# A change to a kernel

A Trainium2 kernel in Tile for eight cores. Each change is traced through the code before it is run; then its result is given, and at the end why.

## The inputs

From the reference program:

~~~python
kernel_name = 'mk_macaron_d1_jaxref_r8_874bb7'
~~~

The reference program's inputs, by name, type and shape, before any split over the cores:

~~~text
L0_attn_x: bfloat16 [4, 512, 128]
L0_attn_attn_W: bfloat16 [128, 256]
L0_attn_attn_b: bfloat16 [256]
L0_attn_freq_W: bfloat16 [256, 64]
L0_attn_freq_b: bfloat16 [64]
L0_attn_out_W: bfloat16 [128, 128]
L0_attn_out_b: bfloat16 [128]
L0_attn_proj_W: bfloat16 [128, 128]
L0_attn_proj_b: bfloat16 [128]
L0_attn_identity: bfloat16 [128]
L0_ffn_norm_weight: bfloat16 [128]
L0_ffn_router_w: bfloat16 [8, 128]
L0_ffn_router_b: bfloat16 [8]
L0_ffn_fc1_w: bfloat16 [8, 512, 128]
L0_ffn_fc1_b: bfloat16 [8, 512]
L0_ffn_fc2_w: bfloat16 [8, 128, 512]
L0_ffn_fc2_b: bfloat16 [8, 128]
~~~

## The kernel

This version passes the check below.

~~~python
import contextlib
import math
import concourse.bass as bass
from concourse import mybir
F32 = mybir.dt.float32
BF = mybir.dt.bfloat16
F16 = mybir.dt.float16
I32 = mybir.dt.int32
I16 = mybir.dt.int16
ALU = mybir.AluOpType
ACT = mybir.ActivationFunctionType
AX = mybir.AxisListType
ALL = [list(range(8))]
PASSES = 5
NWARM = 4
NJ = 16
NT1 = 17.0
TURN = 65536.0
SCALE = TURN / (2.0 * math.pi)
MAGIC = 12582912.0
def input_shard_spec():
    e8 = ("core_a", "core_b", "hbm")
    return {
        "L0_attn_x": (("core_a", "core_b"), None, None),
        "L0_ffn_fc1_w": (e8, None, None),
        "L0_ffn_fc1_b": (e8, None),
        "L0_ffn_fc2_w": (e8, None, None),
    }
def kernel(tc, ins, outs):
    nc = tc.nc
    x = ins["L0_attn_x"]
    V, S, G_, P = nc.vector, nc.scalar, nc.gpsimd, nc.tensor
    ET = mybir.EngineType
    LNEXP = "natural_log_exp_and_others"
    msched = contextlib.ExitStack()
    msched.enter_context(tc.manual_schedule(engines={ET.DVE, ET.PE, ET.Activation}))
    S.preload_act_table_set(LNEXP)
    with tc.sbuf_pool(name="sb", bufs=1) as sb:
        def T(name, shape, dt=F32):
            return sb.tile(shape, dt, name=name)
        def bcast(dst, src, pattern, stream, kind="repeat"):
            with tc.collective(replica_groups=ALL, shared_outs=[dst], sems=1, stream=stream) as cc:
                (recv,) = cc.sems
                inc = cc.remote_dma_broadcast_einops(dst, src, remote_sem=recv, **{kind: pattern})
                cc.wait_inc(recv, inc, acquire=[dst])
        def col(ap):
            return ap.rearrange("(p o) -> p o", o=1)
        f2b = T("f2b", [128, 128], BF)
        ones = T("ones", [128, 128], BF)
        V.memset(ones[:], 1.0)
        vpid = V.partition_id()
        par = V.snap(vpid % 2)
        V.memset(f2b[:], 0.0)
        grTs = {tag: T("grT" + tag, [128, 256], BF) for tag in "AB"}
        xa = T("xa", [128, 4, 128], BF)
        nc.sync.dma_start(out=xa[:], in_=x[0].rearrange("(p r) c -> p r c", r=4))
        wr8 = T("wr8", [8, 128], BF)
        S.dma_start(out=wr8[:], in_=ins["L0_ffn_router_w"][:, :])
        nw8 = T("nw8", [8, 128], BF)
        nc.sync.dma_start(out=nw8[:], in_=ins["L0_ffn_norm_weight"][:].partition_broadcast(8))
        nw = T("nw", [128, 1], BF)
        nc.sync.dma_start(out=nw[:], in_=col(ins["L0_ffn_norm_weight"][:]))
        f1w = T("f1w", [128, 4, 128], BF)
        S.dma_start(out=f1w[:], in_=ins["L0_ffn_fc1_w"][0].rearrange("(p k) h -> p k h", k=4))
        rb = T("rb", [128, 8], BF)
        nc.sync.dma_start(out=rb[:], in_=ins["L0_ffn_router_b"][:].partition_broadcast(128))
        f2w = T("f2w", [128, 512], BF)
        S.dma_start(out=f2w[:], in_=ins["L0_ffn_fc2_w"][0])
        aw = T("aw", [128, 256], BF)
        nc.sync.dma_start(out=aw[:], in_=ins["L0_attn_attn_W"][:, :])
        ow = T("ow", [128, 128], BF)
        nc.sync.dma_start(out=ow[:], in_=ins["L0_attn_out_W"][:, :])
        wf = T("wf", [128, 2, 64], BF)
        nc.sync.dma_start(out=wf[:], in_=ins["L0_attn_freq_W"][:, :].rearrange("(t c) f -> c t f", t=2))
        f1b = T("f1b", [128, 4], BF)
        nc.sync.dma_start(out=f1b[:], in_=ins["L0_ffn_fc1_b"][0].rearrange("(p k) -> p k", k=4))
        bq = T("bq", [128, 1], BF)
        nc.sync.dma_start(out=bq[:], in_=col(ins["L0_attn_attn_b"][0:128]))
        obc = T("obc", [128, 1], BF)
        nc.sync.dma_start(out=obc[:], in_=col(ins["L0_attn_out_b"][:]))
        idc = T("idc", [128, 1], BF)
        nc.sync.dma_start(out=idc[:], in_=col(ins["L0_attn_identity"][:]))
        fbr = T("fbr", [128, 64], BF)
        nc.sync.dma_start(out=fbr[:], in_=ins["L0_attn_freq_b"][:].partition_broadcast(128))
        nc.sync.dma_start(out=f2b[0:8], in_=ins["L0_ffn_fc2_b"][:, :])
        bv = T("bv", [128, 128], BF)
        nc.sync.dma_start(out=bv[:], in_=ins["L0_attn_attn_b"][128:256].partition_broadcast(128))
        obr = T("obr", [128, 128], BF)
        nc.sync.dma_start(out=obr[:], in_=ins["L0_attn_out_b"][:].partition_broadcast(128))
        pw = T("pw", [128, 128], BF)
        nc.sync.dma_start(out=pw[:], in_=ins["L0_attn_proj_W"][:, :])
        pbr = T("pbr", [128, 128], BF)
        nc.sync.dma_start(out=pbr[:], in_=ins["L0_attn_proj_b"][:].partition_broadcast(128))
        idb = T("idb", [128, 128], BF)
        G_.affine_select(out=idb[:], in_=ones[:], compare_op=ALU.is_equal, fill=0.0,
                         base=0, pattern=[[-1, 128]], channel_multiplier=1)
        id8 = T("id8", [8, 8])
        cen = T("cen", [128, 128], BF)
        nwf = T("nwf", [128, 1])
        f1bf = T("f1bf", [128, 4])
        eps10 = T("eps10", [128, 1])
        eps5 = T("eps5", [128, 1])
        on1 = ones[:]
        row1 = ones[0:1, :]
        wn8 = T("wn8", [8, 128])
        wsum = T("wsum", [8, 2])
        wc8 = T("wc8", [8, 128])
        class Banks:
            def __init__(self, name):
                self.pool = tc.psum_pool(name=name, bufs=1, reuse_waits="tile")
                self.ps = self.pool.__enter__()
            def r(self):
                return self.ps.tile([128, 512], F32, name="r", bufs=2)
            def tr(self, n=128):
                return self.r()[:, 0:n // 2].bitcast(BF)
            def one(self, name):
                return self.ps.tile([128, 512], F32, name=name)
            def close(self):
                self.pool.__exit__(None, None, None)
        B = Banks("psm")
        wrT = T("wrT", [128, 8])
        x0b = T("x0b", [128, 2, 128], BF)
        def stats(tag, xin, mul, eps, between=None, mid=None):
            st = T("st" + tag, [128, 2, 6])
            mv = T("mv" + tag, [128, 2, 2])
            bs = T("bs" + tag, [128, 2])
            rs = T("rs" + tag, [128, 2])
            if not between:
                for t in range(2):
                    V.bn_stats(out=st[:, t, :], in_=xin[t])
            for t in range(2):
                if between:
                    V.bn_stats(out=st[:, t, :], in_=xin[t])
                    if t:
                        mid(mv, rs)
                V.bn_aggr(out=mv[:, t, :], in_=st[:, t, :])
                if between and t:
                    between(t)
                S.activation(out=bs[:, t:t + 1], in_=mv[:, t, 1:2], func=ACT.Ln, scale=mul, bias=eps[:, 0:1])
                if between and not t:
                    between(t)
                S.activation(out=rs[:, t:t + 1], in_=bs[:, t:t + 1], func=ACT.Exp, scale=-0.5)
            return mv, rs
        def front(tag, xin, mv, rs, xt, lbank, tbank, early, wbank=None, keep=None, lbank2=None, xn=None):
            pk = T("pk" + tag, [128, 16])
            src = [lbank[:, 0:8], lbank[:, 8:16]]
            if xn is None:
                xn = T("xn" + tag, [128, 2, 128], BF)
            xall = [T("xall%d" % t + tag, [128, 8, 128], BF) for t in range(2)]
            xTb = [T("xTb%d" % t + tag, [128, 128], BF) for t in range(2)]
            pxn = [None, None]
            def norm(t):
                V.tensor_scalar(out=xn[:, t, :], in0=xin[t], scalar1=mv[:, t, 0:1],
                                scalar2=rs[:, t:t + 1], op0=ALU.subtract, op1=ALU.mult)
            def turn(t):
                pxn[t] = tbank(t)
                return P.transpose(pxn[t], xn[:, t, :], idb[:])
            def send(t):
                V.tensor_copy(xTb[t][:], pxn[t])
                bcast(xall[t][:], xTb[t][:], "R p f -> S p R f", "x%d" % t)
            def logits(t):
                return P.matmul(src[t], lhsT=xt[t], rhs=wrT[:], start=True, stop=True)
            lg = T("lg" + tag, [128, 2, 8])
            nmx = T("nmx" + tag, [128, 2])
            ex = T("ex" + tag, [128, 2, 8])
            sm = T("sm" + tag, [128, 2])
            rsm = T("rsm" + tag, [128, 2])
            p = T("p" + tag, [128, 8, 2])
            def logit(t):
                V.scalar_tensor_tensor(out=lg[:, t, :], in0=src[t], scalar=rs[:, t:t + 1], in1=rb[:],
                                       op0=ALU.mult, op1=ALU.add)
            if early:
                router()
                f1trans(0)
                norm(0)
                turn(0)
                V.tensor_copy(wrT[:], pr)
                V.tensor_copy(nwf[:], nw[:])
                send(0)
                norm(1)
                S.activation(out=e18[:], in_=q18[:], func=ACT.Exp)
                f1copy(0)
                logits(0)
                lastp = logits(1)
                f1trans(1)
                f1copy(1)
                turn(1)
                f2p = f2trans()
            else:
                wb = wbank
            if not early:
                logits(0)
                src[1] = lbank2()
                logits(1)
                turn(0)
                logit(0)
                send(0)
                lastp = warm(18, wb)
                keep()
            for t in range(0 if early else 1, 2):
                logit(t)
            if early:
                send(1)
            V.tensor_reduce(out=nmx[:], in_=lg[:], axis=AX.X, op=ALU.max, negate=True)
            if early:
                V.tensor_scalar(out=cen[:], in0=idb[:], scalar1=-1.0 / 128, scalar2=None, op0=ALU.add)
                V.tensor_copy(f2T[:].rearrange("p k f -> p (k f)"), f2p)
            else:
                norm(1)
                turn(1)
                warm(5, wb)
            for t in range(2):
                laste = S.activation(out=ex[:, t, :], in_=lg[:, t, :], func=ACT.Exp, bias=nmx[:, t:t + 1])
            V.tensor_reduce(out=sm[:], in_=ex[:], axis=AX.X, op=ALU.add)
            if not early:
                V.tensor_copy(xTb[1][:], pxn[1])
            V.reciprocal(out=rsm[:], in_=sm[:])
            lastv = V.tensor_tensor(out=p[:].rearrange("p e t -> p t e"), in0=ex[:],
                                    in1=rsm[:].unsqueeze(2).to_broadcast([128, 2, 8]), op=ALU.mult)
            bcast(pk[:].rearrange("p (r t) -> p r t", t=2), p[:], "R p S t -> S p R t", "z", "rearrange")
            if not early:
                bcast(xall[1][:], xTb[1][:], "R p f -> S p R f", "x1")
            return p, pk, xall, ex, (lastv, laste, lastp)
        x0s = [x0b[:, t, :] for t in range(2)]
        xtA = T("xtA", [128, 256])
        f1T = T("f1T", [128, 4, 128], BF)
        f2T = T("f2T", [128, 4, 128], BF)
        w3 = T("w3", [128, 384], BF)
        wqm = T("wqm", [128, 256], BF)
        wqf, wmf, wvc = wqm[:, 0:128], wqm[:, 128:256], w3[:, 256:384]
        bqf = T("bqf", [128, 128])
        rows = T("rows", [128, 3, 128], BF)
        brz, bru, brp = (rows[:, i, :] for i in range(3))
        idr = T("idr", [128, 128], BF)
        win = T("win", [128, 256], BF)
        wf2 = wf[:].rearrange("c t f -> c (t f)")
        i18 = T("i18", [128, 18])
        jp1 = i18[:, 1:17]
        q18 = T("q18", [128, 18])
        r18 = T("r18", [128, 18])
        e18 = T("e18", [128, 18])
        d17 = T("d17", [128, 17])
        dw = T("dw", [128, 16])
        def search(tag, pk, fill):
            bank = B.one("pc")
            pc = bank[:, 0:64]
            thr, lo, w, base = e18[:, 1:17], None, None, None
            for it in range(PASSES):
                def tl(name, n=1):
                    return T("%s%d" % (name, it) + tag, [128, n])
                mk = T("mk%d" % (it % 2) + tag, [128, 16, NJ], BF)
                V.tensor_tensor(out=mk[:], in0=pk[:].unsqueeze(2).to_broadcast([128, 16, NJ]),
                                in1=thr.unsqueeze(1).to_broadcast([128, 16, NJ]), op=ALU.is_ge)
                if it == 0 and tag == "A":
                    warm(8, bank[:, 128:256])
                for g in range(4):
                    P.matmul(pc, lhsT=on1, rhs=mk[:, 4 * g:4 * g + 4, :], start=(g == 0), stop=(g == 3))
                if 0 < it < PASSES - 1:
                    wq, base = tl("wq"), tl("base", NJ)
                    V.tensor_scalar(out=wq[:], in0=w[:], scalar1=1.0 / NT1, scalar2=None, op0=ALU.mult)
                    V.scalar_tensor_tensor(out=base[:], in0=jp1, scalar=wq[:, 0:1], in1=lo[:].to_broadcast([128, NJ]),
                                           op0=ALU.mult, op1=ALU.add)
                fill(it, bank[:, 64:])
                cn = tl("cn", NJ)
                V.tensor_reduce(out=cn[:], in_=pc.rearrange("p (i j) -> p j i", i=4), axis=AX.X, op=ALU.add)
                jk, nlo = tl("jk", NJ), tl("lo")
                if it == 0:
                    jk2, nw = tl("jk2", NJ), tl("w")
                    V.scalar_tensor_tensor(out=jk[:], in0=cn[:], scalar=256.0, in1=dw[:],
                                           op0=ALU.is_ge, op1=ALU.mult, accum_out=nw[:])
                    V.scalar_tensor_tensor(out=jk2[:], in0=cn[:], scalar=256.0, in1=d17[:, 0:16],
                                           op0=ALU.is_ge, op1=ALU.mult, accum_out=nlo[:])
                    nthr = tl("thr", NJ)
                    V.scalar_tensor_tensor(out=nthr[:], in0=jp1, scalar=nw[:, 0:1], in1=nlo[:].to_broadcast([128, NJ]),
                                           op0=ALU.mult, op1=ALU.add)
                    w = nw
                else:
                    n = tl("n")
                    V.tensor_scalar(out=jk[:], in0=cn[:], scalar1=256.0, scalar2=None, op0=ALU.is_ge,
                                    op1=ALU.add, accum_out=n[:])
                    if it < PASSES - 1:
                        nthr = tl("thr", NJ)
                        V.scalar_tensor_tensor(out=nthr[:], in0=w[:].to_broadcast([128, NJ]), scalar=n[:, 0:1],
                                               in1=base[:], op0=ALU.mult, op1=ALU.add)
                    V.scalar_tensor_tensor(out=nlo[:], in0=n[:], scalar=w[:, 0:1], in1=lo[:],
                                           op0=ALU.mult, op1=ALU.add)
                    if it < PASSES - 1:
                        w = wq
                lo, thr = nlo, nthr[:]
                yield
            gkf = T("gkf" + tag, [128, 16])
            V.scalar_tensor_tensor(out=gkf[:], in0=pk[:], scalar=lo[:, 0:1], in1=pk[:], op0=ALU.is_ge, op1=ALU.mult)
            gk = T("gk" + tag, [128, 16], BF)
            gki = V.tensor_copy(gk[:], gkf[:])
            gr = T("gr" + tag, [128, 8, 2], BF)
            bcast(gr[:], gk[:].rearrange("p (r t) -> p r t", t=2), "R p S t -> S p R t", "g", "rearrange")
            yield gkf, gr, gki
        def ffn(tag, xall, pk, fill):
            hTs = [T("hT%d" % t + tag, [128, 4, 1024], BF) for t in range(2)]
            pys = {}
            def fc1(n):
                t, k = n // 4, n % 4
                if n == 2:
                    hs = [B.r()[:] for hf in range(2)]
                else:
                    ph = B.ps.tile([128, 1024], F32, name="ph", bufs=2)
                    hs = [ph[:, hf * 512:(hf + 1) * 512] for hf in range(2)]
                for hf in range(2):
                    P.matmul(hs[hf], lhsT=f1T[:, k, :], rhs=xall[t][:, hf * 4:(hf + 1) * 4, :], start=True, stop=True)
                if n == 2:
                    for hf in range(2):
                        S.activation(out=hTs[t][:, k, hf * 512:(hf + 1) * 512], in_=hs[hf], func=ACT.Gelu,
                                     bias=f1bf[:, k:k + 1])
                else:
                    S.activation(out=hTs[t][:, k, :], in_=ph[:], func=ACT.Gelu, bias=f1bf[:, k:k + 1])
            pys = [[None, None], [None, None]]
            def fc2(t, k, gs=(0, 1)):
                for g in gs:
                    if k == 0:
                        if t == g:
                            pys[t][g] = B.r()[:]
                        elif t:
                            pys[t][g] = B.ps.tile([128, 1024], F32, name="ph", bufs=2)[:, 0:512]
                        else:
                            pys[t][g] = B.one("pw")[:]
                    for i in range(4):
                        r = 4 * g + i
                        P.matmul(pys[t][g][:, i * 128:(i + 1) * 128], lhsT=hTs[t][:, k, r * 128:(r + 1) * 128],
                                 rhs=f2T[:, k, :], start=(k == 0 and i == 0), stop=(k == 3 and i == 3))
            yes = [T("ye%d" % t + tag, [128, 8, 128], BF) for t in range(2)]
            yr = [T("yr%d" % t + tag, [128, 8, 128], BF) for t in range(2)]
            def quarter(t, g):
                return yes[t][:, 4 * g:4 * g + 4, :], pys[t][g].rearrange("p (r f) -> p r f", r=4)
            def gv(t, g):
                return gkf[:].rearrange("p (r t) -> p r t", t=2)[:, 4 * g:4 * g + 4, t]
            def send(t):
                bcast(yr[t][:], yes[t][:], "R p S f -> S p R f", "y%d" % t, "rearrange")
            if tag == "B":
                warm(4, B.one("pw"))
            def gaps(it, bank):
                if it < PASSES - 1:
                    fill(it, bank)
                else:
                    dst, src = quarter(0, 1)
                    V.tensor_copy(dst[:, 1:4], src[:, 1:4])
            sr = search(tag, pk, gaps)
            fc1(0)
            fc1(1)
            fc1(2)
            next(sr)
            fc1(3)
            fc2(0, 0, (1,))
            fc2(0, 1, (1,))
            next(sr)
            fc1(4)
            fc2(0, 0, (0,))
            fc2(0, 1, (0,))
            fc2(0, 2, (0,))
            next(sr)
            fc2(0, 2, (1,))
            fc1(5)
            fc2(0, 3, (0,))
            fc1(6)
            next(sr)
            fc2(0, 3, (1,))
            fc1(7)
            fc2(1, 0, (1,))
            fc2(1, 1, (1,))
            next(sr)
            for k in range(4):
                fc2(1, k, (0,))
            S.copy(*quarter(0, 0))
            dst, src = quarter(0, 1)
            S.copy(dst[:, 0], src[:, 0])
            fc2(1, 2, (1,))
            fc2(1, 3, (1,))
            gkf, gr, gki = next(sr)
            with tc.issue_after(gki.ins):
                send(0)
            dst, src = quarter(1, 0)
            for i in range(4):
                S.activation(out=dst[:, i, :], in_=src[:, i, :], func=ACT.Copy, scale=gv(1, 0)[:, i:i + 1])
            dst, src = quarter(1, 1)
            V.tensor_tensor(out=dst, in0=src, in1=gv(1, 1).unsqueeze(2).to_broadcast([128, 4, 128]), op=ALU.mult)
            send(1)
            warm(12, B.ps.tile([128, 1024], F32, name="ph", bufs=2))
            dg = T("dg" + tag, [128, 128, 5], BF)
            dga = T("dga" + tag, [128, 3, 128], BF)
            g0 = T("g0" + tag, [128, 5], BF)
            grT = grTs[tag]
            gsum = T("gsum" + tag, [128, 2])
            g2 = T("g2" + tag, [128, 2])
            rg = T("rg" + tag, [128, 2])
            g0f = T("g0f" + tag, [128, 3])
            S.copy(g0f[:], gr[:, 5:8, 0])
            for i in range(3):
                S.activation(out=dga[:, i, :], in_=idb[:], func=ACT.Copy, scale=g0f[:, i:i + 1])
            pg = B.tr(256)[0:8]
            for t in range(2):
                P.transpose(pg[:, t * 128:(t + 1) * 128], gr[:, :, t], idb[:])
            V.tensor_copy(g0[:], gr[:, 0:5, 0])
            V.tensor_tensor(out=dg[:], in0=i8[:], in1=g0[:].unsqueeze(1).to_broadcast([128, 128, 5]), op=ALU.mult)
            V.tensor_copy(grT[0:8], pg)
            V.tensor_reduce(out=gsum[:], in_=gr[:].rearrange("p e t -> p t e"), axis=AX.X, op=ALU.add)
            V.tensor_scalar(out=g2[:], in0=gsum[:], scalar1=1e-9, scalar2=2.0, op0=ALU.max, op1=ALU.mult)
            V.reciprocal(out=rg[:], in_=g2[:])
            fill(PASSES + 1)
            pos = [B.r()[:, 0:128] for t in range(2)]
            def combine(t):
                for e in range(8):
                    if t == 0 and e == 5:
                        for i in range(2):
                            P.matmul(pos[i], lhsT=grT[:, i * 128:(i + 1) * 128], rhs=f2b[:], start=(i == 1), stop=False)
                    w = idb[:] if t else (dg[:, :, e] if e < 5 else dga[:, e - 5, :])
                    P.matmul(pos[t], lhsT=w, rhs=yr[t][:, e, :], start=(e == 0 and t == 0), stop=(e == 7))
                return pos[t]
            return combine, rg
        def residual(out, po, rg, t, xin):
            V.scalar_tensor_tensor(out=out, in0=po, scalar=rg[:, t:t + 1], in1=xin, op0=ALU.mult, op1=ALU.add)
        def warm(n, bank):
            for _ in range(n):
                P.matmul(bank[:, 0:128], lhsT=on1, rhs=on1, start=True, stop=True)
        wb = B.ps.tile([128, 1024], F32, name="ph", bufs=2)
        warm(21, wb)
        V.memset(eps10[:], 1e-10)
        V.memset(eps5[:], 1e-5)
        G_.iota(i18[:], pattern=[[1, 18]], base=0, channel_multiplier=0, allow_small_or_imprecise_dtypes=True)
        G_.tensor_scalar(out=q18[:], in0=i18[:], scalar1=-1.0, scalar2=16.0, op0=ALU.mult, op1=ALU.add)
        G_.tensor_scalar(out=r18[:], in0=q18[:], scalar1=10.0, scalar2=0.0, op0=ALU.subtract, op1=ALU.max)
        G_.tensor_tensor(out=r18[:], in0=r18[:], in1=r18[:], op=ALU.mult)
        G_.tensor_scalar(out=r18[:], in0=r18[:], scalar1=-3.1, scalar2=None, op0=ALU.mult)
        G_.tensor_scalar(out=q18[:], in0=q18[:], scalar1=-0.5, scalar2=None, op0=ALU.mult)
        G_.tensor_tensor(out=q18[:], in0=q18[:], in1=r18[:], op=ALU.add)
        V.tensor_copy(x0b[:], xa[:].rearrange("p (k r) c -> p k r c", r=2)[:, :, bass.ds(par, 1), :]
                      .rearrange("p k o c -> p k (o c)"))
        pxt = B.tr(256)
        for t in range(2):
            P.transpose(pxt[:, t * 128:(t + 1) * 128], x0s[t], idb[:])
        warm(8, wb)
        pf1 = B.ps.tile([128, 1024], F32, name="ph", bufs=2)[:, 0:256].bitcast(BF)
        stA, mvA, bsA, rsA = T("stA", [128, 2, 6]), T("mvA", [128, 2, 2]), T("bsA", [128, 2]), T("rsA", [128, 2])
        def lnexp(t):
            S.activation(out=bsA[:, t:t + 1], in_=mvA[:, t, 1:2], func=ACT.Ln, scale=1.0 + 1e-5, bias=eps10[:, 0:1])
            S.activation(out=rsA[:, t:t + 1], in_=bsA[:, t:t + 1], func=ACT.Exp, scale=-0.5)
        V.bn_stats(out=stA[:, 0, :], in_=x0s[0])
        V.scalar_tensor_tensor(out=wn8[:], in0=wr8[:], scalar=1.0, in1=nw8[:], op0=ALU.mult, op1=ALU.mult,
                               accum_out=wsum[:, 0:1])
        V.bn_aggr(out=mvA[:, 0, :], in_=stA[:, 0, :])
        V.tensor_copy(id8[:], idb[0:8, 0:8])
        lnexp(0)
        V.tensor_scalar(out=wsum[:, 1:2], in0=wsum[:, 0:1], scalar1=1.0 / 128, scalar2=None, op0=ALU.mult)
        V.bn_stats(out=stA[:, 1, :], in_=x0s[1])
        V.tensor_scalar(out=wc8[:], in0=wn8[:], scalar1=wsum[:, 1:2], scalar2=None, op0=ALU.subtract)
        V.bn_aggr(out=mvA[:, 1, :], in_=stA[:, 1, :])
        S.copy(xtA[:], pxt)
        lnexp(1)
        pr = B.one("pc")[:, 0:8]
        def router():
            P.transpose(pr, wc8[:], id8[:])
        def f1trans(h):
            for k in (2 * h, 2 * h + 1):
                P.transpose(pf1[:, k * 128:(k + 1) * 128], f1w[:, k, :], idb[:])
        def f1copy(h):
            S.activation(out=f1T[:, 2 * h:2 * h + 2, :].rearrange("p k f -> p (k f)"), in_=pf1[:, h * 256:(h + 1) * 256], func=ACT.Copy, scale=nwf[:, 0:1])
        def f2trans():
            pt = B.tr(512)
            for k in range(4):
                P.transpose(pt[:, k * 128:(k + 1) * 128], f2w[:].rearrange("p (f k) -> p f k", k=4)[:, :, k], idb[:])
            return pt
        pA, pkA, xallA, exA, _ = front("A", x0s, mvA, rsA, [xtA[:, 0:128], xtA[:, 128:256]], B.one("pw"),
                                       lambda t: B.tr(), True)
        pair = vpid // 2
        src01 = [V.snap(9 - 9 * par + 2 * pair), V.snap(7 * par + 2 * pair + 1)]
        gdum = T("gdum", [128, 1])
        S.activation(out=gdum[:], in_=exA[:, 1, 0:1], func=ACT.Gelu)
        V.tensor_tensor(out=d17[:], in0=e18[:, 1:18], in1=e18[:, 0:17], op=ALU.subtract)
        V.tensor_copy(f1bf[:], f1b[:])
        V.tensor_tensor(out=dw[:], in0=d17[:, 1:17], in1=d17[:, 0:16], op=ALU.subtract)
        p3 = B.one("pw")
        P.matmul(p3[:, 0:128], lhsT=aw[:, 0:128], rhs=cen[:], start=True, stop=True)
        P.matmul(p3[:, 128:256], lhsT=ow[:], rhs=idb[:], start=True, stop=True)
        P.matmul(p3[:, 256:384], lhsT=cen[:], rhs=aw[:, 128:256], start=True, stop=True)
        V.tensor_scalar(out=dw[:], in0=dw[:], scalar1=1.001 / NT1, scalar2=None, op0=ALU.mult)
        V.tensor_copy(w3[:], p3[:, 0:384])
        warm(7, wb)
        tot = T("tot", [128, 128])
        hib = T("hib", [128, 128], BF)
        e4 = T("e4", [128, 2])
        shm = T("shm", [128, 128], BF)
        xid = T("xid", [128, 130], BF)
        win0 = T("win0", [128, 128], BF)
        pbs = []
        def fill(it, pb=None):
            if it == 0:
                V.memset(scl[:], SCALE)
                poolconst()
            elif it == 1:
                pbs.append(pb)
                P.matmul(pb[:, 0:128], lhsT=bq[:].to_broadcast([128, 128]), rhs=wf2, start=True, stop=True)
                P.matmul(pb[:, 128:256], lhsT=obc[:].to_broadcast([128, 128]), rhs=wf2, start=True, stop=True)
                P.matmul(pb[:, 256:320], lhsT=idc[:].to_broadcast([128, 128]), rhs=wf[:, 0, :], start=True, stop=True)
            elif it == PASSES + 2:
                V.tensor_scalar(out=bqf[:], in0=pbs[0][:, 0:128], scalar1=SCALE, scalar2=None, op0=ALU.mult)
                V.tensor_scalar(out=idr[0:1].rearrange("p (h f) -> p h f", h=2),
                                in0=pbs[0][0:1, 256:320].unsqueeze(1).to_broadcast([1, 2, 64]), scalar1=SCALE, scalar2=None,
                                op0=ALU.mult)
            elif it == 6:
                V.tensor_scalar(out=bru[0:1], in0=pbs[0][0:1, 128:256], scalar1=SCALE, scalar2=None, op0=ALU.mult)
                V.tensor_copy(shm[:], xid[:, bass.ds(par, 128)])
                V.tensor_copy(win0[:], win[:, bass.ds(127 + par, 128)])
            elif it == 5:
                p2 = B.one("pw")
                for h in range(2):
                    P.matmul(p2[:, h * 128:(h + 1) * 128], lhsT=w3[:, h * 128:(h + 1) * 128], rhs=wf2, start=True, stop=True)
                V.tensor_scalar(out=wqm[:], in0=p2[:, 0:256], scalar1=SCALE, scalar2=None, op0=ALU.mult)
        i8 = T("i8", [128, 128, 5], BF)
        scl = T("scl", [128, 1])
        def poolconst():
            first = G_.tensor_scalar(out=tot[:, 0:64], in0=fbr[:], scalar1=scl[:, 0:1], scalar2=None, op0=ALU.mult)
            with tc.issue_after(first.ins):
                G_.tensor_scalar(out=tot[:, 64:128], in0=fbr[:], scalar1=scl[:, 0:1], scalar2=TURN / 4, op0=ALU.mult,
                                 op1=ALU.add)
                for tag in "AB":
                    G_.memset(grTs[tag][:], 0.0)
                G_.memset(rows[:], 0.0)
                G_.memset(idr[:], 0.0)
                G_.tensor_copy(hib[:], tot[:])
                G_.memset(idr[32:33, :], MAGIC)
                G_.tensor_copy(idr[64:65, :], hib[64:65, :])
                G_.tensor_tensor(out=idr[96:97, :], in0=tot[96:97, :], in1=hib[96:97, :], op=ALU.subtract)
                G_.memset(e4[:], 0.0)
                G_.memset(e4[0:1, 0:1], 1.0)
                for i in range(1, 4):
                    G_.memset(e4[32 * i:32 * i + 1, 0:2], 1.0)
                for h in range(2):
                    G_.tensor_scalar(out=win[:, h * 128:(h + 1) * 128], in0=ones[:], scalar1=e4[:, h:h + 1], scalar2=None,
                                     op0=ALU.mult)
                G_.memset(xid[:], 0.0)
                G_.tensor_copy(xid[:, 1:129], idb[:])
                G_.tensor_copy(i8[:], idb[:].unsqueeze(2).to_broadcast([128, 128, 5]))
                G_.tensor_copy(brz[0:1], obr[0:1, :])
                G_.tensor_copy(brp[0:1], pbr[0:1, :])
        combineA, rgA = ffn("A", xallA, pkA, fill)
        S.preload_act_table_set(LNEXP)
        x1 = T("x1", [128, 2, 128])
        x1b = T("x1b", [128, 2, 128], BF)
        x1T = T("x1T", [128, 256], BF)
        ua0 = T("ua0", [128, 2, 64], BF)
        ub0 = T("ub0", [128, 2, 2, 64], BF)
        uall = T("uall", [128, 2, 8, 64], BF)
        vv = T("vv", [128, 2, 128])
        st = T("sta", [128, 2, 6])
        mv = T("mva", [128, 2, 2])
        bs = T("bsa", [128, 2])
        rs = T("rsa", [128, 2])
        pus, pos = [None, None], [None, None]
        for t in range(2):
            pos[t] = combineA(t)
            residual(x1b[:, t, :], pos[t], rgA, t, x0b[:, t, :])
            V.bn_stats(out=st[:, t, :], in_=x1b[:, t, :])
            if t == 0:
                fill(PASSES)
        wb = B.one("pw")
        ph1 = B.ps.tile([128, 1024], F32, name="ph", bufs=2)
        for t in range(2):
            pt = ph1[:, t * 512:t * 512 + 64].bitcast(BF)
            P.transpose(pt, x1b[:, t, :], idb[:])
            warm((5, 4)[t], wb)
            S.copy(x1T[:, t * 128:(t + 1) * 128], pt)
            V.bn_aggr(out=mv[:, t, :], in_=st[:, t, :])
        fill(PASSES + 2)
        S.activation(out=bs[:], in_=mv[:, :, 1], func=ACT.Ln, bias=eps5[:, 0:1])
        S.activation(out=rs[:], in_=bs[:], func=ACT.Exp, scale=-0.5)
        pu = B.ps.tile([128, 1024], F32, name="ph", bufs=2)
        pus = [pu[:, 0:512], pu[:, 512:1024]]
        for t in range(2):
            P.matmul(pus[t][:, 0:128], lhsT=x1T[:, t * 128:(t + 1) * 128], rhs=wqf, start=True, stop=True)
            P.matmul(pus[t][:, 128:256], lhsT=x1T[:, t * 128:(t + 1) * 128], rhs=wvc, start=True, stop=True)
        for t in range(2):
            V.scalar_tensor_tensor(out=ua0[:, t, :], in0=pus[t][:, 0:64], scalar=rs[:, t:t + 1], in1=bqf[:, 0:64],
                                   op0=ALU.mult, op1=ALU.add)
            bcast(uall[:, t], ua0[:, t, :], "R p f -> S p R f", "u%d" % t)
        warm(24, wb)
        for t in range(2):
            V.scalar_tensor_tensor(out=ub0[:, t], in0=pus[t][:, 64:128].unsqueeze(1).to_broadcast([128, 2, 64]),
                                   scalar=rs[:, t:t + 1], in1=bqf[:, 64:128].unsqueeze(1).to_broadcast([128, 2, 64]),
                                   op0=ALU.mult, op1=ALU.add)
        def vvs(t):
            V.scalar_tensor_tensor(out=vv[:, t, :], in0=pus[t][:, 128:256], scalar=rs[:, t:t + 1], in1=bv[:],
                                   op0=ALU.mult, op1=ALU.add)
        vvs(0)
        vvs(1)
        uap = T("uap", [128, 2, 2, 64], BF)
        upr = uall[:].rearrange("p t r f -> p (t r) f")
        for t in range(2):
            V.tensor_copy(uap[:, t], upr[:, bass.ds(src01[t], 1), :].to_broadcast([128, 2, 64]))
        sdum = T("sdum", [128, 1])
        S.activation(out=sdum[:], in_=rs[:, 0:1], func=ACT.Sin, scale=1e-6)
        x1g = T("x1g", [128, 2, 128])
        for t in range(2):
            S.activation(out=x1g[:, t, :], in_=pos[t], func=ACT.Copy, scale=rgA[:, t:t + 1])
        msched.close()
        B.close()
        xh = T("xh", [128, 2, 128], BF)
        xl = T("xl", [128, 2, 128], BF)
        for t in range(2):
            G_.tensor_tensor(out=x1[:, t, :], in0=x1g[:, t, :], in1=x0b[:, t, :], op=ALU.add)
            G_.tensor_copy(xh[:, t, :], x1[:, t, :])
        for t in range(2):
            G_.tensor_tensor(out=xl[:, t, :], in0=x1[:, t, :], in1=xh[:, t, :], op=ALU.subtract)
        def half(u, a):
            return u[:, a].rearrange("p d f -> p (d f)")
        pse_pool = tc.psum_pool(name="pse", bufs=1, reuse_waits="tile")
        pse = pse_pool.__enter__()
        U, D, R, pzz, ppx, ppt = ([None, None] for _ in range(6))
        xt2 = [T("xt2%d" % t, [128, 128]) for t in range(2)]
        nxt = [None, None]
        def const(step, t):
            pf = pse.tile([128, 128], F32, name="pf%d" % t, bufs=2)[:]
            if step == 0:
                w = win0[:] if t == 0 else win[:, 128:256]
            else:
                sh = (1 - t) if step == 1 else 1 << (step - 2)
                w = win[:, 128 - sh:256 - sh]
            P.matmul(pf, lhsT=idr[:], rhs=w, start=True, stop=False)
            nxt[t] = pf
        x2 = T("x2", [128, 2, 128])
        def keep():
            for t in range(2):
                S.copy(x2[:, t, :], ppx[t])
        yT = T("yT", [128, 2, 128], BF)
        with tc.manual_schedule(engines={ET.PE, ET.Activation, ET.DVE}):
            for t in range(2):
                const(0, t)
            def small(name, t):
                return sb.tile([128, 1], F32, name="%s%d" % (name, t), bufs=2)
            US, DS = {}, {}
            zz, uu, ss, r = ([None, None] for _ in range(4))
            def scan(step, tiles):
                if step == 0:
                    for t in tiles:
                        P.matmul(nxt[t], lhsT=half(ub0, t), rhs=idb[:], start=False, stop=False)
                    for t in tiles:
                        P.matmul(nxt[t], lhsT=half(uap, t), rhs=(shm if t == 0 else idb)[:], start=False, stop=True)
                for t in tiles:
                    pf = nxt[t]
                    if step:
                        U, D = US[step - 1], DS[step - 1]
                        src, sh = (1 - t, 1 - t) if step == 1 else (t, 1 << (step - 2))
                        P.matmul(pf, lhsT=half(U[t], 1), rhs=D[t][:], start=False, stop=False)
                        P.matmul(pf[:, sh:128], lhsT=half(U[src], 0), rhs=D[src][:, 0:128 - sh], start=False, stop=True)
                    ss[t] = sb.tile([128, 128], BF, name="s%d" % t, bufs=2)
                    low = pf.bitcast(I16).rearrange("p (n two) -> p n two", two=2)[:, :, 0]
                    S.activation(out=ss[t][:], in_=low, func=ACT.Sin, scale=2.0 * math.pi / TURN * (1.0 - 2e-7))
                for t in tiles:
                    zz[t] = pse.tile([128, 128], F32, name="zz%d" % t)[:]
                    for k in range(NWARM if step else 0, -1, -1):
                        P.matmul(zz[t], lhsT=on1, rhs=brz, start=True, stop=(k > 0))
                for t in tiles:
                    uu[t] = pse.tile([128, 128], F32, name="uu%d" % t)[:]
                    if step < 8:
                        P.matmul(uu[t], lhsT=on1, rhs=bru, start=True, stop=False)
                        const(step + 1, t)
                for t in tiles:
                    P.matmul(zz[t], lhsT=ss[t][:], rhs=ow[:], start=False, stop=True)
                m, me = ({t: small(n, t) for t in tiles} for n in ("m", "me"))
                for t in tiles:
                    V.tensor_reduce(out=m[t][:], in_=zz[t], axis=AX.X, op=ALU.max, apply_absolute_value=True)
                for t in tiles:
                    V.tensor_scalar(out=me[t][:], in0=m[t][:], scalar1=1e-6, scalar2=None, op0=ALU.add)
                if step == 8 and tiles == (1,):
                    outproj(0)
                    turn_y(0, V.tensor_copy)
                for t in tiles:
                    r[t] = small("r", t)
                    V.reciprocal(out=r[t][:], in_=me[t][:])
                if step < 8:
                    for t in tiles:
                        P.matmul(uu[t], lhsT=ss[t][:], rhs=wmf, start=False, stop=True)
                    U, D = US.setdefault(step, [None, None]), DS.setdefault(step, [None, None])
                    for t in tiles:
                        U[t] = sb.tile([128, 2, 2, 64], BF, name="us%d" % t, bufs=2)
                        S.copy(U[t][:], uu[t].rearrange("p (a f) -> p a f", a=2).unsqueeze(2).to_broadcast([128, 2, 2, 64]))
                        D[t] = sb.tile([128, 128], BF, name="d%d" % t, bufs=2)
                        V.tensor_scalar(out=D[t][:], in0=idb[:], scalar1=r[t][:, 0:1], scalar2=None, op0=ALU.mult)
                else:
                    for t in tiles:
                        ppx[t] = uu[t]
                        yy = T("yy%d" % t, [128, 128], BF)
                        V.scalar_tensor_tensor(out=yy[:], in0=zz[t], scalar=r[t][:, 0:1], in1=vv[:, t, :],
                                               op0=ALU.mult, op1=ALU.mult)
                        pzz[t] = yy
            def outproj(t):
                P.matmul(ppx[t], lhsT=on1, rhs=brp, start=True, stop=False)
                for a in (xh, xl):
                    P.matmul(ppx[t], lhsT=idb[:], rhs=a[:, t, :], start=False, stop=False)
                ppt[t] = pse.tile([128, 128], F32, name="pf%d" % t, bufs=2)[:]
                P.matmul(ppt[t], lhsT=brp, rhs=on1, start=True, stop=False)
                for a in (xh, xl):
                    P.matmul(ppt[t], lhsT=a[:, t, :], rhs=idb[:], start=False, stop=False)
            def turn_y(t, copy):
                pyt = pse.tile([128, 128], F32, name="pf%d" % t, bufs=2)[:, 0:64].bitcast(BF)
                P.transpose(pyt, pzz[t][:], idb[:])
                copy(yT[:, t, :], pyt)
            scan(0, (0, 1))
            for step in range(1, 9):
                for t in range(2):
                    scan(step, (t,))
            S.preload_act_table_set(LNEXP)
            outproj(1)
            wb = pse.tile([128, 128], F32, name="zz0")
            for t in range(2):
                if t:
                    warm(4, wb)
                    turn_y(1, S.copy)
                    warm(5, wb)
                P.matmul(ppx[t], lhsT=yT[:, t, :], rhs=pw[:], start=False, stop=True)
                P.matmul(ppt[t], lhsT=pw[:], rhs=yT[:, t, :], start=False, stop=True)
            warm(6, wb)
            xnB = T("xnB", [128, 2, 128], BF)
            mvB, rsB = stats("fB", ppx, 1.0 + 1e-5, eps10, lambda t: S.copy(xt2[t][:], ppt[t]),
                             lambda mv, rs: V.tensor_scalar(out=xnB[:, 0, :], in0=ppx[0], scalar1=mv[:, 0, 0:1],
                                                            scalar2=rs[:, 0:1], op0=ALU.subtract, op1=ALU.mult))
            pB, pkB, xallB, exB, lastsB = front("B", ppx, mvB, rsB, [xt2[0][:], xt2[1][:]],
                                                pse.tile([128, 128], F32, name="zz1"),
                                                lambda t: pse.tile([128, 128], F32, name="pf%d" % t, bufs=2)[:, 0:64].bitcast(BF),
                                                False, wb, keep,
                                                lambda: pse.tile([128, 128], F32, name="pf0", bufs=2)[:, 0:8], xnB)
        gdum2 = T("gdum2", [128, 1])
        S.activation(out=gdum2[:], in_=exB[:, 1, 0:1], func=ACT.Gelu)
        pse_pool.__exit__(None, None, None)
        B = Banks("psn")
        x3 = T("x3", [128, 2, 128], BF)
        with tc.manual_schedule(engines={ET.DVE, ET.PE, ET.Activation}):
            combineB, rgB = ffn("B", xallB, pkB, lambda it, bank=None: None)
            for t in range(2):
                residual(x3[:, t, :], combineB(t), rgB, t, x2[:, t, :])
        B.close()
        ov = outs[0].rearrange("b (p k r) c -> p b k (r c)", k=2, r=2)
        for t in range(2):
            every = T("every%d" % t, [128, 8, 128], BF)
            bcast(every[:], x3[:, t, :], "R p f -> S p R f", "o%d" % t)
            ev = every[:].rearrange("p (b r) c -> p b (r c)", r=2)
            for h in range(2):
                (nc.scalar if t and h else nc.sync).dma_start(out=ov[:, 2 * h:2 * h + 2, t, :], in_=ev[:, 2 * h:2 * h + 2])
~~~

## The check

Each version is built for the chip and then run in the instruction-level simulator with its race detector on. The run must end, and the outputs must be finite and agree with the reference within bounds. A version can fail by a data race, a semaphore race, a deadlock, NaN or inf, wrong values, a read of memory that it has not written, or a refusal by the build. The simulator fills memory that was never written with NaN and refuses most reads of bytes that still belong to an earlier tile. Tile gives a tile its slot at its first write; tiles of one tag take their slots in the order in which the code first writes them, while other ready work may be reordered; a deadlock over slots is found when the kernel is built. The race detector takes semaphore waits and drains, with what follows from them, as order. Queue order serves between TensorE's matmuls and transposes, except in the row-tile case below; on another engine it does not order a compute instruction's write after an earlier compute instruction's read, whatever the distance. It also counts as data races, when nothing orders them, two engines on one PSUM bank and 32-partition quadrant, reads included; two matmuls from different row tiles of one tiling mode into one bank and quadrant; and two Pool instructions in which different Q7 cores both read or both write the same 16 partitions, the cores being counted from each operand's start partition. A wait on an engine's compute instruction covers its earlier compute instructions. Most reads of SBUF or PSUM bytes last written under another tensor's name are refused, padding included.

## Change 1, to the kernel above

~~~diff
--- before.py
+++ after.py
@@ -672,7 +672,7 @@
                     outproj(0)
                     turn_y(0, V.tensor_copy)
                 for t in tiles:
-                    r[t] = small("r", t)
+                    r[t] = small("r", t) if step == 8 else sb.tile([128, 1], BF, name="rb%d" % t, bufs=2)
                     V.reciprocal(out=r[t][:], in_=me[t][:])
                 if step < 8:
                     for t in tiles:
~~~

### Trace

1. The diff has one hunk, inside `scan`. `r[t]` was `small("r", t)`, an F32 `[128, 1]` tile of tag `r0` or `r1` with two slots. For steps 0 to 7 it becomes a BF `[128, 1]` tile named `rb0` or `rb1`, `bufs=2`. At step 8 it stays the F32 `small`. No PSUM bank, semaphore or index changes.

2. Do the new names collide? `T("rb", [128, 8], BF)` is `rb`, a different string. The printed tags `m0`, `me0`, `s0`, `d0`, `us0` and `r0` differ from `rb0`, and no other printed tile is `rb0` or `rb1`. A shared slot of mixed dtype does not arise.

3. Which lines read `r[t]`? There are two. For step < 8: `V.tensor_scalar(out=D[t][:], in0=idb[:], scalar1=r[t][:, 0:1], scalar2=None, op0=ALU.mult)`. For step 8: `V.scalar_tensor_tensor(out=yy[:], in0=zz[t], scalar=r[t][:, 0:1], in1=vv[:, t, :], ...)`. The expression `step == 8` selects F32 exactly where the second branch, `else` of `if step < 8`, runs, so only the first reader sees BF.

4. Trips by hand. Step 0, `tiles=(0, 1)`: `rb0` and `rb1` are first written by `V.reciprocal`, then read by the two `D` instructions. Step 1 writes the second slot of `rb0`, then of `rb1`. Step 2 returns to the first slot of `rb0`, whose last reader is step 0's `D[0]`, earlier on the Vector queue; Tile tracks that release. Step 7 makes the eighth allocation of each tag. Step 8 makes the only allocation of `r0` and of `r1`. Could a slot wait form a cycle? Every reader of a slot precedes its next writer in code order on the same manually ordered engine, so the wait points backwards and closes.

5. Is the reciprocal ordered before `D`? Both are VectorE, and the Trainium skill's VectorE page warns that the DRAIN does not make a same-engine read-after-write safe, naming a `[P,1]` scalar operand. Here the write and the read go through one tile, and Tile generates the semaphores for its dependencies; `manual_schedule` fixes issue order, and no line shown turns that tracking off. The order therefore comes from a wait, not from the queue.

6. Is a BF scalar legal for `V.tensor_scalar`? The copies `nwf` and `f1bf` raise a suspicion, since they turn BF columns to F32 before use. Their readers are `S.activation` scale and bias, another engine. For VectorE, the Trainium skill's page on scalar operands says a `[P, 1]` pointer scalar can be read at its own dtype, converted to fp32 on load, with bf16 probed bit-exact. Its one restriction is that two pointer scalars share a dtype, and `scalar2=None` leaves just one.

7. Is a BF output of `V.reciprocal` legal? Destination is SBUF, so the 4-byte write rule of PSUM is not involved. `[128, 1]` at 2-byte elements starts aligned in its padded slot. The instruction accumulates nothing: no `accum_out` and no reduction, so a low-precision accumulation check has no object. Whether the builder has a narrower check on this call is not shown by the printed lines.

8. Do values change? Before: `r` in fp32, `D = round_bf16(idb * r)`, with `idb` 1 on the diagonal and 0 off it. So the diagonal was `round_bf16(r)`. After: `r` is rounded to BF at the reciprocal's write; 1 times that number is representable in BF, so `D`'s write rounds nothing further. The diagonal is the same number, rounded once in both cases. Off the diagonal, 0 times a finite value is 0. Finiteness: `me = max|zz| + 1e-6`, so `r` is at most about 1e6, well within BF range. The matmuls with `D[t]` in step + 1 get the same operand.

9. Does the step-8 output suffer? `yy` uses `r` unrounded, in F32, as before. At trip `step == 8, tiles == (1,)`, `outproj(0)` and `turn_y(0, ...)` read `pzz[0]`, `ppx[0]`, `xh` and `xl`, not `r`. Closed.

10. Space: four extra tiny slots beside the old ones; growth is small. The start partition of every operand stays 0, so the VectorE quadrant condition is not engaged.

11. Weighing: the riskiest new access is the BF pointer scalar in `D`'s `tensor_scalar`. The closing line is `D[t] = sb.tile([128, 128], BF, ...)`: the product was rounded to BF already, so moving the rounding earlier loses nothing, and the engine reads that dtype. What remains is a dtype check by the builder that no line shows. The forecast is a pass, with a refusal by the build as the next candidate.

Verdict before the run: it passes the check (chance of passing: 80 in 100).

### Result

The version was refused by the build.

~~~text
ValueError: Not accumulating in float32! This might be a precision bug. Fix or silence `with nc.allow_low_precision(reason=...):`
~~~

## Trying a fix

Step 7 came close: it held that a low-precision accumulation check "has no object" in `V.reciprocal`, and left a narrower builder check open. The message says that something does not accumulate in float32, and names neither an instruction nor a line. Likely it is `V.reciprocal(out=r[t][:], in_=me[t][:])`: the change gives it a BF destination at steps 0 to 7, through `r[t] = small("r", t) if step == 8 else sb.tile([128, 1], BF, ...)`. The other printed reciprocals, into `rsm` and `rg`, write F32. The `D` instruction wrote BF from `idb` before the change too; only its scalar's dtype is new, and it has no `accum_out`. A repair has to let the reciprocal write F32 and still hand `D` a BF scalar. A `V.tensor_copy` between them does that, as `gk` is made from `gkf`; returning `rb0` and `rb1` to F32 would undo the change, and silencing the check would step round it.

~~~diff
--- before.py
+++ after.py
@@ -673,6 +673,9 @@
                     turn_y(0, V.tensor_copy)
                 for t in tiles:
-                    r[t] = small("r", t) if step == 8 else sb.tile([128, 1], BF, name="rb%d" % t, bufs=2)
-                    V.reciprocal(out=r[t][:], in_=me[t][:])
+                    rf = small("r", t)
+                    V.reciprocal(out=rf[:], in_=me[t][:])
+                    r[t] = rf if step == 8 else sb.tile([128, 1], BF, name="rb%d" % t, bufs=2)
+                    if step < 8:
+                        V.tensor_copy(r[t][:], rf[:])
                 if step < 8:
                     for t in tiles:
~~~

The reciprocal writes F32 at all nine steps, and an ordinary F32 to BF copy rounds it once, so the diagonal of `D` keeps its value. Tags `r0` and `r1` are written nine times each over two slots, every reader standing earlier on the Vector queue, so no slot cycle arises. Space grows by four small slots over the original. The main risk is a builder check on the BF pointer scalar of `D`, which the first refusal may have hidden. Chance of passing: 77 in 100.

The patched version passed the check.

The pass confirms that the refusal lay in the BF output of `V.reciprocal`: only that write changed, while `D` still reads a BF scalar, which the build accepts. The patch cures the fault for the check; the patched version was not run on a chip. It gives up the reciprocal's direct BF write, keeps an F32 tile beside `rb0` and `rb1`, and adds 16 small Vector copies. No other printed reciprocal needs mending.

## Why change 1 failed

The rule that decides the case comes from the message together with the run: the builder wants a float32 output from `V.reciprocal`, although the call shows no reduction and no `accum_out`. An ordinary `V.tensor_copy` may round the result to BF afterwards. Before the change `small("r", t)` gave the call an F32 tile at every step, so the check had nothing to refuse.

On a chip. The build refuses this version, so no program exists and nothing reaches a chip.

The trace in hindsight. Step 7 went wrong: "The instruction accumulates nothing: no `accum_out` and no reduction, so a low-precision accumulation check has no object." It took the check's name for its scope and assumed that an elementwise call lies outside it. Step 11 also misplaced the risk: it called the BF pointer scalar of `D` the riskiest new access, but the build accepts that scalar in the patched version. It carried the builder's check only as the next candidate after a pass.

The printed code offered a hint, not a proof: the outputs `rsm`, `rg` and `r[t]` of the passing kernel are all F32, while `tensor_scalar` and `tensor_copy` write BF freely.

The value argument of step 8 carries over to the patched version, where the copy does the one rounding, and agrees with its pass. So does step 6 on the BF scalar. Step 2's tag list and step 4's eight allocations per `rb` tag recount correctly for the changed version.

To carry over. When a change narrows the output of `V.reciprocal` to bf16, expect the builder's float32 check to apply, even though the call reduces nothing; write the reciprocal in F32 and round it with a copy, or, where the rounding is intended, use the `nc.allow_low_precision(reason=...)` that the message offers. Showing that the rounding is harmless does not show that the builder accepts it.
